# A change to a kernel

A Trainium2 kernel in raw Bass for eight cores. Each change is traced through the code before it is run; then its result is given, and at the end why.

## The inputs

From the reference program:

~~~python
kernel_name = 'mk_seq_preln_d1_jaxref_2048_41bc7e'
def setup_inputs(seed: int = 0):
    np.random.seed(seed)
    _w = jnp.asarray
    def _L0_attn_setup():
        import jax, jax.numpy as jnp
        import numpy as np
        B, S, DIM = (2, 2048, 2048)
        H, HD = (16, 128)
        WIN = 512
        ROPE_BASE = 10000.0
        INIT_STD = 0.02
        def _rope(x, cos, sin):
            x1 = x[..., 0::2]
            x2 = x[..., 1::2]
            c = cos[None, None]
            s = sin[None, None]
            r1 = x1 * c - x2 * s
            r2 = x1 * s + x2 * c
            return jnp.stack([r1, r2], axis=-1).reshape(x.shape)
        key = jax.random.key(seed)
        ks = jax.random.split(key, 5)
        x = jax.random.normal(ks[0], (B, S, DIM), dtype=jnp.float32)
        Wq = jax.random.normal(ks[1], (DIM, DIM), dtype=jnp.float32) * INIT_STD
        Wk = jax.random.normal(ks[2], (DIM, DIM), dtype=jnp.float32) * INIT_STD
        Wv = jax.random.normal(ks[3], (DIM, DIM), dtype=jnp.float32) * INIT_STD
        Wo = jax.random.normal(ks[4], (DIM, DIM), dtype=jnp.float32) * INIT_STD
        return {'x': x, 'Wq': Wq, 'Wk': Wk, 'Wv': Wv, 'Wo': Wo}
    _L0_attn_in = _L0_attn_setup()
    def _L0_ffn_setup():
        import jax, jax.numpy as jnp
        import numpy as np
        key = jax.random.key(seed)
        k1, k2, k3, k4, k5 = jax.random.split(key, 5)
        B, L, H, N = (2, 2048, 2048, 8192)
        x = jax.random.normal(k1, (B, L, H), dtype=jnp.float32)
        W0 = jax.random.normal(k2, (N, H), dtype=jnp.float32) * (1.0 / np.sqrt(H))
        bias0 = jax.random.normal(k3, (N,), dtype=jnp.float32) * 0.02
        W1 = jax.random.normal(k4, (H, N), dtype=jnp.float32) * (1.0 / np.sqrt(N))
        bias1 = jax.random.normal(k5, (H,), dtype=jnp.float32) * 0.02
        return {'x': x, 'W0': W0, 'bias0': bias0, 'W1': W1, 'bias1': bias1}
    _L0_ffn_in = _L0_ffn_setup()
    _d = {
        "L0_attn_x": _L0_attn_in["x"],
        "L0_attn_Wq": _L0_attn_in["Wq"],
        "L0_attn_Wk": _L0_attn_in["Wk"],
        "L0_attn_Wv": _L0_attn_in["Wv"],
        "L0_attn_Wo": _L0_attn_in["Wo"],
        "L0_ffn_W0": _L0_ffn_in["W0"],
        "L0_ffn_bias0": _L0_ffn_in["bias0"],
        "L0_ffn_W1": _L0_ffn_in["W1"],
        "L0_ffn_bias1": _L0_ffn_in["bias1"],
    }
    _x0 = _d["L0_attn_x"]
    _d["L0_attn_x"] = jax.random.normal(jax.random.fold_in(jax.random.key(seed), 1), (2, 8192, 2048), dtype=_x0.dtype)
    del _x0
    return _d
~~~

## The kernel

This version passes the check below. Parts that the changes do not touch are left out, as marked.

~~~python
import numpy as np
import ml_dtypes
from contextlib import ExitStack
import concourse.bass as bass
import concourse.mybir as mybir
from concourse.bass_utils import run_bass_kernel_spmd
F32 = mybir.dt.float32
F16 = mybir.dt.float16
BF16 = mybir.dt.bfloat16
AF = mybir.ActivationFunctionType
OP = mybir.AluOpType
AX = mybir.AxisListType
BF = ml_dtypes.bfloat16
B, S, D, H, HD, WIN = 2, 8192, 2048, 16, 128, 512
TOWN = 2048
CTX = TOWN + WIN
NI = D // 128
NT0 = CTX // 128
DFF = 8192
SCALE = float(HD) ** -0.5
NEGM = -1.0e9
EPS = 1e-5
DMA_SCRATCH = 16384
NPROJ = 224
NWO = 64
NQ = 4 * (NPROJ + NWO)
NSTEP = 256
NGRP = 64
NPAIR = 72
def item(i):
    u, r = divmod(i, 28)
    if r < 4:
        return u, 0, "kkvv"[r], r % 2
    b, r = divmod(r - 4, 6)
    return u, b + 1, "kkqqvv"[r], r % 2
def pair_of(i):
    u, r = divmod(i, 28)
    if r < 4:
        return 9 * u
    b, r = divmod(r - 4, 6)
    return 9 * u + 1 + 2 * b + r // 2
def step(s):
    u, r = divmod(s, 32)
    return u, 1 + r // 8, (r // 4) % 2, r % 4
def table(keys):
    t = {}
    for n, q in keys:
        t.setdefault(q, []).append(n)
    return t
S_KEY = [44 + (7 * s) // 2 + max(0, 16 - s // 4) for s in range(NSTEP)]
T_KEY = [k + 4 for k in S_KEY]
G_KEY = [T_KEY[4 * g + 3] + 5 for g in range(NGRP)]
V_KEY = [k + 3 for k in G_KEY]
PAIR_LAST = [i for i in range(NPROJ) if item(i)[2] != "v" and item(i)[3] == 1]
R_KEY = [4 * i + 10 for i in PAIR_LAST]
NTWO = 12
TR_KEY = ([-20, -15, -10, -5] + [4 * t for t in range(8)]
          + [32, 37, 42, 47, 52, 58, 64, 70])
TR_GAP = [0] * NTWO + [3] * (NT0 - NTWO)
def wq(t):
    return 4 * NPROJ + 16 * t
L2T_ITEM = [max(4 * t + 12, 20 + 2 * t) for t in range(8)]
L2T_KEY = [4 * (NPROJ + w) for w in L2T_ITEM]
T_S = table(enumerate(S_KEY))
T_T = table(enumerate(T_KEY))
T_G = table(enumerate(G_KEY))
T_V = table(enumerate(V_KEY))
T_M = table((s, k + 1) for s, k in enumerate(S_KEY))
T_X = table((s, k + 2) for s, k in enumerate(S_KEY))
T_N = table((s, k + 3) for s, k in enumerate(S_KEY))
T_O = table((g, k + 2) for g, k in enumerate(V_KEY))
T_OST = table((g, k + 3) for g, k in enumerate(V_KEY))
T_EV = table((i, 4 * i + 4) for i in range(NPROJ))
T_SW = table((r, 4 * i + 5) for r, i in enumerate(PAIR_LAST))
T_RM = table(enumerate(R_KEY))
T_RA = table((r, k + 1) for r, k in enumerate(R_KEY))
T_TR = [table((t, k + r * TR_GAP[t]) for t, k in enumerate(TR_KEY))
        for r in range(2)]
T_TE = [table((t, k + (2 if t < NTWO else 1 + 3 * r))
              for t, k in enumerate(TR_KEY)) for r in range(2)]
T_ST = table((t, k - 5) for t, k in enumerate(TR_KEY))
T_NM = table((t, k - 4) for t, k in enumerate(TR_KEY))
T_LN = table((t, k - 3) for t, k in enumerate(TR_KEY))
T_YA = table((w, 4 * (NPROJ + w) + 4) for w in range(NWO))
T_YS = table((w, 4 * (NPROJ + w) + 5) for w in range(NWO))
T_NM2 = table((t, wq(t) + 22) for t in range(16))
T_LN2 = table((t, wq(t) + 23) for t in range(16))
T_YST = table((t, wq(t) + 20) for t in range(16))
T_LST = table((t, wq(t) + 27) for t in range(16))
T_XL = table((t, max(wq(t) - 28, 0 if t == 0 else 4 * NPROJ + 1))
             for t in range(16))
T_LL = table((t, max(wq(t) + 28, L2T_KEY[t] - 12 if t < 2 else
                     L2T_KEY[t - 2] + 4)) for t in range(8))
T_L2T = table(enumerate(L2T_KEY))
T_L2E = table((t, k + 1) for t, k in enumerate(L2T_KEY))
T_TSUM = table([(0, L2T_KEY[7] + 4)])
Q0, Q1 = -26, NQ + 32
F2U = []
for _op in range(2):
    for _v in range(4):
        for _t in range(8):
            _p = 38 * _op + 8 * _v + (_t & ~1)
            if _op == 1 and _v == 0 and _t < 2:
                continue
            F2U.append((_op, _t, _p, 8))
# ... lines 106 to 108 left out
NPOS = 76
F2_FIRST = [min(u for u, (o, t, p, n) in enumerate(F2U) if p <= q < p + n)
            for q in range(NPOS)]
F2_LAST = [max(u for u, (o, t, p, n) in enumerate(F2U) if p <= q < p + n)
           for q in range(NPOS)]
F2_T0 = {(o, t): min(u for u, x in enumerate(F2U) if x[:2] == (o, t))
         for o in range(2) for t in range(8)}
F2_V0 = {(o, t): max(u for u, x in enumerate(F2U)
                     if x[:2] == (o, t) and x[2] - 38 * o < 8)
         for o in range(2) for t in range(8)}
F2_V1 = {(o, t): min(u for u, x in enumerate(F2U)
                     if x[:2] == (o, t) and x[2] - 38 * o >= 8)
         for o in range(2) for t in range(8)}
F2_T1 = {(o, t): max(u for u, x in enumerate(F2U) if x[:2] == (o, t))
         for o in range(2) for t in range(8)}
NW1 = 12
W1S_MID = table([(8, 1), (9, 1)] + [
    (q, F2_FIRST[q] - 2 + (q & 1)) for q in range(10, NPOS)
    if not 38 <= q < 46] + [(38, 30), (39, 30), (40, 31), (41, 31)])
W1S_END = table((q, 33) for q in range(42, 46))
def build_nc():
    nc = bass.Bass("TRN2", target_bir_lowering=False,
                   dynamic_dma_scratch_size=DMA_SCRATCH)
    def dram_in(name, shape, dtype=F32):
        return nc.dram_tensor(name, shape, dtype, kind="ExternalInput").ap()
    def dram_tmp(name, shape, dtype):
        return nc.dram_tensor(name, shape, dtype, kind="Internal").ap()
    x_ctx = dram_in("x_ctx", [CTX, D])
    wqkv = dram_in("wqkv", [8 * 3 * 4 * 128, 1024])
    wo_l = dram_in("wo_l", [4 * 128, 8192])
    w0_l = dram_in("w0_l", [16 * 128, 8192])
    w1_l = dram_in("w1_l", [64 * 128, 2048])
    bias0_t = dram_in("bias0_t", [128, 64])
    bias1_r = dram_in("bias1_r", [1, D])
    cc_in = dram_in("cc", [128, CTX], F16)
    ss_in = dram_in("ss", [128, CTX], F16)
    mrow_in = dram_in("mrow", [1, 128], BF16)
    one_in = dram_in("one", [1, 32], BF16)
    idh_in = dram_in("idh", [128, 128], F16)
    mgt_in = dram_in("mgt", [128, 128], F16)
    mle_in = dram_in("mle", [128, 128], F16)
    pm_in = dram_in("pm", [128, 128], mybir.dt.uint8)
    o_sp = dram_tmp("o_sp", [4 * 128, 16 * 512], F16)
    y_sp = dram_tmp("y_sp", [TOWN, D], F32)
    l2_sp = dram_tmp("l2_sp", [TOWN, D], F16)
    g_sp = dram_tmp("g_sp", [8 * 128, 32 * 896], F16)
    out = nc.dram_tensor("out", [TOWN, D], F32, kind="ExternalOutput").ap()
    FB = (nc.sbuf_base + 31) // 32 * 32
    def at(name, shape, dt, off):
        return nc.alloc_sbuf_tensor_at(name, shape, dt, offset=FB + off)
    ln1T = [at(f"ln1T{b}", [128, 8192], F16, 16384 * b) for b in range(5)]
    wb = [[at(f"wb{j}{k}", [128, 4096], F16, 81920 + 24576 * j + 8192 * n)
           for n, k in enumerate("kvq")] for j in range(2)]
    xb = [at(f"xb{j}", [128, D], F32, 106496 + 8192 * j) for j in range(3)]
    kr = [at(f"kr{b}", [128, 1024], F16, 131072 + 2048 * b) for b in range(5)]
    vr = [at(f"vr{b}", [128, 1024], F16, 141312 + 2048 * b) for b in range(5)]
    qr = [at(f"qr{b}", [128, 1024], F16, 151552 + 2048 * b) for b in range(4)]
    ccs = at("ccs", [128, CTX], F16, 159744)
    sss = at("sss", [128, CTX], F16, 164864)
    pb = [at(f"pb{j}", [128, 512], F16, 169984 + 1024 * j) for j in range(4)]
    pt = [at(f"pt{j}", [128, 2048], F16, 174080 + 4096 * j) for j in range(2)]
    ptb = [at(f"ptb{j}", [128, 512], F16, 182272 + 1024 * j) for j in range(2)]
    ost = [at(f"ost{j}", [128, 512], F16, 184320 + 1024 * j) for j in range(4)]
    eb = [at(f"er{j}", [128, 1024], F16, 190464 + 2048 * j) for j in range(3)]
    es = [at(f"es{j}", [128, 1024], F16, 196608 + 2048 * j) for j in range(3)]
    lnb = [at(f"lnb{j}", [128, D], F16, 202752 + 4096 * j) for j in range(2)]
    wo = [at(f"wo{c}", [128, 8192], F16, 16384 * c) for c in range(4)]
    oT = [at("oT0", [128, 8192], F16, 81920), at("oT1", [128, 8192], F16, 114688)]
    yb = [at(f"yb{j}", [128, D], F32, o) for j, o in
          enumerate((98304, 106496, 65536, 73728))]
    xop = [at("xop0", [128, 7 * 4096], F16, 131072),
           at("xop1", [128, 7 * 4096], F16, 0)]
    w0r = [at(f"w0r{j}", [128, 16 * 512], F16, 81920 + 16384 * j)
           for j in range(3)]
    w0s = [at("w0s0", [128, 3 * 1024], F16, 196608),
           at("w0s1", [128, 3 * 1024], F16, 57344)]
    ts1 = at("ts1", [128, 512], F32, 63488)
    tac = at("tac", [128, 512], F32, 65536)
    tcc = at("tcc", [128, 512], F32, 67584)
    gst = [at("gst0", [128, 4 * 896], F16, 69632),
           at("gst1", [128, 4 * 896], F16, 202752)]
    l2b = [at(f"l2b{j}", [128, D], F16, 188416 + j * 4096) for j in range(2)]
    b1t = at("b1t", [128, D], F32, 73728)
    aq = [at("aq0", [128, 8 * 896], F16, 114688),
          at("aq1", [128, 8 * 896], F16, 81920)]
    w1s = [at(f"w1s{j}", [128, 7 * 512], F16, o) for j, o in enumerate(
        [131072 + 7168 * j for j in range(8)] + [96256, 103424, 196608, 203776])]
    ebuf = [at(f"eb{j}", [128, 2048], F32, 8192 * (j - 1) if j else 188416)
            for j in range(8)]
    qa = [at(f"qa{j}", [128, 512], F32, 57344 + 2048 * j) for j in range(8)]
    idh = at("idh_s", [128, 128], F16, 210944)
    mgt = at("mgt_s", [128, 128], F16, 211200)
    mle = at("mle_s", [128, 128], F16, 211456)
    pm = at("pm_s", [128, 128], mybir.dt.uint8, 211712)
    mrow = at("mrow_s", [1, 128], BF16, 211840)
    one = at("one_s", [1, 32], BF16, 212096)
    bias0_s = at("bias0_s", [128, 64], F32, 212160)
    stats = at("stats", [128, 48], F32, 212416)
    sm = at("sm", [128, 28], F32, 212608)
    aggr, rstd, nmr = sm[:, 0:4], sm[:, 4:6], sm[:, 6:8]
    rstdl, nmean, eps_t = sm[:, 8:10], sm[:, 10:12], sm[:, 12:13]
    sums, nmax, rec = sm[:, 16:20], sm[:, 20:24], sm[:, 24:28]
    ctx = ExitStack()
    with ctx:
        pk = ctx.enter_context(nc.psum_tensor("pk", [128, 3072], F32))
        ptr = [ctx.enter_context(nc.psum_tensor(f"ptr{j}", [128, 1024], F16))
               for j in range(2)]
        fs = {n: ctx.enter_context(nc.semaphore(n)) for n in (
            "sCst", "sRec", "sEps", "sTab", "sMsk", "sBn", "sAg", "sRs", "sNm", "sLn", "sTr",
            "sTe0", "sTe1", "sItem", "sEv", "sRm", "sRope", "sS", "sPc",
            "sMax", "sExp", "sNorm", "sG", "sPV", "sO", "sYe",
            "sL2T", "sXeD", "sXeA", "sXt", "sB0", "sW0S", "sF1P", "sF1E",
            "sF1A", "sGsum", "sGst0", "sGst1", "sA0", "sA1", "sW1S", "sF2P",
            "sF2E", "sB1L", "sYb", "sFin")}
        def sems(name, n):
            return [ctx.enter_context(nc.semaphore(f"{name}{j}"))
                    for j in range(n)]
        sPT = sems("sPT", 4)
        sX, sXp = sems("sX", 3), sems("sXp", 3)
        sWK, sWV, sWQ = sems("sWK", 2), sems("sWV", 2), sems("sWQ", 2)
        sSw, sOst, sOT, sWo = sems("sSw", 3), sems("sOst", 4), sems("sOT", 2), sems("sWo", 4)
        sXw, sYs, sLs, sLL = sems("sXw", 4), sems("sYs", 4), sems("sLs", 2), sems("sLL", 2)
        sW0L, sW1L = sems("sW0L", 3), sems("sW1L", NW1)
        sY, sOut = sems("sY", 8), sems("sOut", 8)
        def sc_bank(s):
            return pk[:, (s % 2) * 512:(s % 2) * 512 + 512]
        def dg_part(s):
            return pk[:, 1024 + (s % 4) * 128:1024 + (s % 4) * 128 + 128]
        def pj_bank(i):
            c = (3, 5)[i % 2] * 512
            return pk[:, c:c + 512]
        pv_bank = pk[:, 2048:2560]
        def tr_bank(t, r):
            return ptr[1 if r == 1 and t < NTWO else 0]
        def pe_transpose(tn, t, r):
            if r == 0:
                tn.wait_ge(fs["sLn"], t + 1)
                if t == 0:
                    tn.wait_ge(fs["sCst"], 16)
            if t < NTWO:
                if t >= 1:
                    tn.wait_ge(fs["sTe1" if r else "sTe0"], t)
            elif r == 1:
                tn.wait_ge(fs["sTe0"], t + 1)
            else:
                tn.wait_ge(fs["sTe0"], t)
                tn.wait_ge(fs["sTe1"], t)
            ins = None
            for j in range(8):
                ins = tn.transpose(
                    tr_bank(t, r)[:, j * 128:(j + 1) * 128],
                    lnb[t % 2][:, (8 * r + j) * 128:(8 * r + j + 1) * 128],
                    idh[:])
            ins.then_inc(fs["sTr"], 1)
        def pe_proj(tn, i, q):
            u, b, kind, half = item(i)
            w = wb[u % 2]["kvq".index(kind)]
            if q == 0:
                if i >= 2:
                    tn.wait_ge(fs["sEv"], i - 1)
                if half == 0 and b <= 1:
                    ws = {"k": sWK, "v": sWV, "q": sWQ}[kind]
                    if (b == 0) == (kind != "q"):
                        tn.wait_ge(ws[u % 2], 64 * (u // 2 + 1))
# ... lines 273 to 275 left out
            bank = pj_bank(i)
            ins = None
            if kind == "v":
                tt, k0 = divmod(q, 2)
# ... lines 280 to 294 left out
        def pe_wo(tn, w, q):
# ... lines 296 to 306 left out
            bank = pj_bank(NPROJ + w)
            ins = None
            for h in range(4 * q, 4 * q + 4):
                o = h * 512 + (t % 4) * 128
                ins = tn.matmul(bank, oT[b % 2][:, o:o + 128],
                                wo[c][:, h * 512:(h + 1) * 512],
                                start=(h == 0), stop=(h == 15))
            if q == 3:
                ins.then_inc(fs["sItem"], 1)
        def pe_scores(tn, s):
            u, b, h, qc = step(s)
            r = 9 * u + 2 * b
            if s % 8 == 0:
                tn.wait_ge(fs["sRope"], r + 1)
            if s == 0:
                tn.wait_ge(fs["sMsk"], 5 * 16)
            if s >= 2:
                tn.wait_ge(fs["sExp"], s - 1)
            bank = sc_bank(s)
            q = qr[b - 1][:, h * 512 + qc * 128:h * 512 + (qc + 1) * 128]
            n1 = 512 - 128 * qc
            k0, k1 = h * 512 + qc * 128, h * 512
            if b == 1:
                tn.matmul(bank[:, 0:n1], mrow[:, :],
                          one[:, :].unsqueeze(1).broadcast_to([1, n1 // 32, 32]),
                          start=True, stop=False)
            tn.matmul(bank[:, 0:n1], q, kr[b - 1][:, k0:k0 + n1],
                      start=(b > 1), stop=True)
            if qc > 0:
                tn.matmul(bank[:, n1:512], q, kr[b][:, k1:k1 + 128 * qc],
                          start=True, stop=True)
            if s >= 1:
                tn.wait_ge(fs["sPc"], s)
            tn.matmul(dg_part(s), q, kr[b][:, k0:k0 + 128],
                      start=True, stop=True).then_inc(fs["sS"], 1)
        def pe_pv(tn, g):
            u, b, h, _ = step(4 * g)
            tn.wait_ge(fs["sG"], 2 * g + 2)
            if g >= 1:
                tn.wait_ge(fs["sO"], g)
            if h == 0:
                tn.wait_ge(fs["sEv"], 28 * u + 6 * b + 4)
            ins = None
            for qc in range(4):
                for j in range(5):
                    kt = qc + j
                    v = vr[b - 1 + kt // 4]
                    c = (kt % 4) * 256 + h * 128
                    if j < 4:
                        p = pt[g % 2][:, qc * 512 + j * 128:
                                      qc * 512 + (j + 1) * 128]
                    else:
                        p = ptb[g % 2][:, qc * 128:(qc + 1) * 128]
                    ins = tn.matmul(pv_bank[:, qc * 128:(qc + 1) * 128],
                                    v[:, c:c + 128], p,
                                    start=(j == 0), stop=(j == 4))
            ins.then_inc(fs["sPV"], 1)
        def act_rstd(sc, n):
            j = n % 2
            sc.wait_ge(fs["sNm"], n + 1)
            sc.activation(rstdl[:, j:j + 1], aggr[:, 2 * j + 1:2 * j + 2],
                          AF.Ln, bias=eps_t).then_inc(fs["sRs"], 1)
            sc.wait_ge(fs["sRs"], 3 * n + 1)
            sc.activation(rstd[:, j:j + 1], rstdl[:, j:j + 1], AF.Exp,
                          scale=-0.5).then_inc(fs["sRs"], 1)
            sc.wait_ge(fs["sRs"], 3 * n + 2)
            sc.activation(nmr[:, j:j + 1], nmean[:, j:j + 1], AF.Identity,
                          scale=rstd[:, j:j + 1]).then_inc(fs["sRs"], 1)
            sc.wait_ge(fs["sRs"], 3 * n + 3)
        def act_norm(sc, t):
            act_rstd(sc, t)
            if t >= 2:
                sc.wait_ge(fs["sTr"], 2 * t - 2)
            sc.activation(lnb[t % 2][:], xb[t % 3][:], AF.Identity,
                          scale=rstd[:, t % 2:t % 2 + 1],
                          bias=nmr[:, t % 2:t % 2 + 1]).then_inc(fs["sLn"], 1)
        def ln1_dst(t, r):
            b, j = divmod(t, 4)
            return ln1T[b][:, :].rearrange("p (k c) -> p k c", k=16)[
                :, 8 * r:8 * r + 8, j * 128:(j + 1) * 128]
        def act_tevac(sc, t):
            sc.wait_ge(fs["sTr"], 2 * t + 2)
            sc.copy(ln1_dst(t, 1), tr_bank(t, 1)[:, :].rearrange(
                "p (k c) -> p k c", k=8)).then_inc(fs["sTe1"], 1)
        def act_item(sc, i):
            u, b, kind, half = item(i)
            sc.wait_ge(fs["sItem"], i + 1)
            if kind == "v":
                if u >= 1:
                    sc.wait_ge(fs["sPV"], 8 * (u - 1) + min(2 * b + 2, 8))
                dst = vr[b][:, half * 512:(half + 1) * 512]
                sc.copy(dst, pj_bank(i)).then_inc(fs["sEv"], 1)
            else:
                r = pair_of(i)
                if r >= 3:
                    sc.wait_ge(fs["sRope"], r - 2)
                dst = eb[r % 3][:, half * 512:(half + 1) * 512]
                sc.activation(dst, pj_bank(i), AF.Copy,
                              scale=SCALE if kind == "q" else 1.0
                              ).then_inc(fs["sEv"], 1)
        def act_exp(sc, s):
            sc.wait_ge(fs["sMax"], s + 1)
            if s >= 4:
                sc.wait_ge(sPT[s % 4], 16 * (s // 4))
            j = s % 4
            sc.activation(pb[j][:], sc_bank(s), AF.Exp,
                          bias=nmax[:, j:j + 1], accum_out=sums[:, j:j + 1]
                          ).then_inc(fs["sExp"], 1)
        def act_out(sc, g):
            sc.wait_ge(fs["sPV"], g + 1)
            if g >= 4:
                sc.wait_ge(sOst[g % 4], 16 * (g // 4))
            sc.copy(ost[g % 4][:], pv_bank).then_inc(fs["sO"], 1)
        def act_norm2(sc, t):
            act_rstd(sc, NT0 + t)
            if t >= 2:
                sc.wait_ge(sLs[t % 2], 16 * (t // 2))
            sc.activation(lnb[t % 2][:], yb[t % 4][:], AF.Identity,
                          scale=rstd[:, t % 2:t % 2 + 1],
                          bias=nmr[:, t % 2:t % 2 + 1]).then_inc(fs["sLn"], 1)
        def dve_stats(v, n, k, src):
            if k == 0 and n >= 2:
                v.wait_ge(fs["sLn"], n - 1)
            c = (n % 2) * 24 + k * 6
            v.bn_stats(stats[:, c:c + 6], src).then_inc(fs["sBn"], 1)
        def dve_chain(v, n):
            j = n % 2
            v.wait_ge(fs["sBn"], 4 * n + 4)
            v.bn_aggr(aggr[:, 2 * j:2 * j + 2], stats[:, 24 * j:24 * j + 24]
                      ).then_inc(fs["sAg"], 1)
            v.wait_ge(fs["sAg"], n + 1)
            v.tensor_scalar(nmean[:, j:j + 1], aggr[:, 2 * j:2 * j + 1],
                            -1.0, None, OP.mult).then_inc(fs["sNm"], 1)
        def dve_tevac(v, t):
            v.wait_ge(fs["sTr"], 2 * t + 1)
            v.tensor_copy(ln1_dst(t, 0), ptr[0][:, :].rearrange(
                "p (k c) -> p k c", k=8)).then_inc(fs["sTe0"], 1)
        def rope_cols(r):
            u, n = divmod(r, 9)
            b = (n + 1) // 2
            return u, b, n > 0 and n % 2 == 0
        def dve_rope_mul(v, r):
            u, b, isq = rope_cols(r)
            v.wait_ge(sSw[r % 3], 32 * (r // 3 + 1))
            if r == 0:
                v.wait_ge(fs["sTab"], 32)
            e = eb[r % 3][:, :].rearrange("p (h c) -> p h c", h=2)
            w = es[r % 3][:, :].rearrange("p (h c) -> p h c", h=2)
            cb = ccs[:, b * 512:(b + 1) * 512].unsqueeze(1).broadcast_to(
                [128, 2, 512])
            sb = sss[:, b * 512:(b + 1) * 512].unsqueeze(1).broadcast_to(
                [128, 2, 512])
            v.tensor_tensor(w, w, sb, OP.mult).then_inc(fs["sRm"], 1)
            v.tensor_tensor(e, e, cb, OP.mult).then_inc(fs["sRm"], 1)
        def dve_rope_add(v, r):
            u, b, isq = rope_cols(r)
            v.wait_ge(fs["sRm"], 2 * r + 2)
            if u >= 1:
                n = 8 * b if isq else min(8 * b + 8, 32)
                v.wait_ge(fs["sS"], 32 * (u - 1) + n)
            dst = qr[b - 1] if isq else kr[b]
            v.tensor_tensor(dst[:], eb[r % 3][:], es[r % 3][:], OP.add
                            ).then_inc(fs["sRope"], 1)
        def dve_merge(v, s):
            v.wait_ge(fs["sS"], s + 1)
            bank = sc_bank(s)
            v.copy_predicated(bank[:, 0:128], pm[:], dg_part(s)
                              ).then_inc(fs["sPc"], 1)
        def dve_max(v, s):
            v.wait_ge(fs["sPc"], s + 1)
            v.tensor_reduce(nmax[:, s % 4:s % 4 + 1], sc_bank(s), AX.X, OP.max,
                            negate=True).then_inc(fs["sMax"], 1)
        def dve_pnorm(v, s):
            j = s % 4
            v.wait_ge(fs["sExp"], s + 1)
            v.reciprocal(rec[:, j:j + 1], sums[:, j:j + 1]
                         ).then_inc(fs["sRec"], 1)
            v.wait_ge(fs["sRec"], s + 1)
            v.tensor_scalar(pb[j][:], pb[j][:], rec[:, j:j + 1], None,
                            OP.mult).then_inc(fs["sNorm"], 1)
        def dve_tri(v, g):
            for qc in range(4):
                v.wait_ge(sPT[qc], 16 * (g + 1))
            src = pt[g % 2][:, :].rearrange("p (q c) -> p q c", q=4)[:, :, 0:128]
            dst = ptb[g % 2][:, :].rearrange("p (q c) -> p q c", q=4)
            le = mle[:, :].unsqueeze(1).broadcast_to([128, 4, 128])
            gt = mgt[:, :].unsqueeze(1).broadcast_to([128, 4, 128])
            v.tensor_tensor(dst, src, le, OP.mult).then_inc(fs["sG"], 1)
            v.wait_ge(fs["sG"], 2 * g + 1)
            v.tensor_tensor(src, src, gt, OP.mult).then_inc(fs["sG"], 1)
        def dve_yadd(v, w):
            t, c = divmod(w, 4)
            v.wait_ge(fs["sItem"], NPROJ + w + 1)
            if c == 0:
                v.wait_ge(sXw[t % 4], 16 * (t // 4 + 1))
            y = yb[t % 4][:, c * 512:(c + 1) * 512]
            v.tensor_tensor(y, y, pj_bank(NPROJ + w), OP.add
                            ).then_inc(fs["sYe"], 1)
        def dve_ystat(v, w):
            t, c = divmod(w, 4)
            v.wait_ge(fs["sYe"], w + 1)
            dve_stats(v, NT0 + t, c, yb[t % 4][:, c * 512:(c + 1) * 512])
        def sp_swap(s, r):
            s.wait_ge(fs["sEv"], PAIR_LAST[r] + 1)
            s.dma_start(es[r % 3][0:64, :], eb[r % 3][64:128, :]
                        ).then_inc(sSw[r % 3], 16)
            s.dma_start(es[r % 3][64:128, :], eb[r % 3][0:64, :]
                        ).then_inc(sSw[r % 3], 16)
        def sp_ptrans(sp, s):
            g, qc = divmod(s, 4)
            sp.wait_ge(fs["sNorm"], s + 1)
            if qc == 0 and g >= 2:
                sp.wait_ge(fs["sPV"], g - 1)
            sp.dma_start_transpose(
                pt[g % 2][:, qc * 512:(qc + 1) * 512].rearrange(
                    "p (j c) -> p j c", j=4),
                pb[s % 4][:]).then_inc(sPT[qc], 16)
        def sp_ostore(s, g):
            u, b, h, _ = step(4 * g)
            s.wait_ge(fs["sO"], g + 1)
            c = (2 * u + h) * 512
            s.dma_start(o_sp[(b - 1) * 128:b * 128, c:c + 512], ost[g % 4][:]
                        ).then_inc(sOst[g % 4], 16)
        def pool_oload(s, b, part):
            g = (48 if part == 0 else 56) + 2 * (b - 1)
            for gg in (g, g + 1):
                s.wait_ge(sOst[gg % 4], 16 * (gg // 4 + 1))
            if part == 0:
                s.wait_ge(fs["sItem"], (196, 224, 240, 256)[b - 1])
            c0, c1 = (0, 14 * 512) if part == 0 else (14 * 512, 8192)
            s.dma_start(oT[(b - 1) % 2][:, c0:c1],
                        o_sp[(b - 1) * 128:b * 128, c0:c1]
                        ).then_inc(sOT[(b - 1) % 2], 16)
        def sp_xload(s, t):
            if t < 4:
                s.wait_ge(fs["sItem"], 196 if t == 0 else 224)
            else:
                s.wait_ge(sYs[t % 4], 16 * (t // 4))
                s.wait_ge(fs["sLn"], NT0 + t - 3)
            s.dma_start(yb[t % 4][:],
                        x_ctx[WIN + t * 128:WIN + (t + 1) * 128, :]
                        ).then_inc(sXw[t % 4], 16)
        def sp_ystore(s, t):
            s.wait_ge(fs["sYe"], 4 * t + 4)
            s.dma_start(y_sp[t * 128:(t + 1) * 128, :], yb[t % 4][:]
                        ).then_inc(sYs[t % 4], 16)
        def sp_l2store(s, t):
            s.wait_ge(fs["sLn"], NT0 + t + 1)
            s.dma_start(l2_sp[t * 128:(t + 1) * 128, :], lnb[t % 2][:]
                        ).then_inc(sLs[t % 2], 16)
        def load_l2(s, t):
            s.wait_ge(sLs[t % 2], 16 * (t // 2 + 1))
            if t < 2:
                s.wait_ge(fs["sRope"], NPAIR)
            else:
                s.wait_ge(fs["sL2T"], 2 * (t - 1))
            s.dma_start(l2b[t % 2][:], l2_sp[t * 128:(t + 1) * 128, :]
                        ).then_inc(sLL[t % 2], 16)
        def bank(u, which):
            c = ((u % 2) * 3 + "XYZ".index(which)) * 512
            return pk[:, c:c + 512]
        def xblk(tp, blk):
            return xop[tp][:, blk * 4096:(blk + 1) * 4096]
        B11, B12, B21, B22, T1, T2, T4 = range(7)
        T3 = B12
        def w0raw(u, kh, nh):
            g = u // 2
            return w0r[g % 3][:, :].rearrange(
                "p (k n) -> p k n", n=512)[
                :, kh * 8:(kh + 1) * 8,
                (u % 2) * 256 + nh * 128:(u % 2) * 256 + (nh + 1) * 128]
        def w0sum(u, i):
            return w0s[u % 2][:, i * 1024:(i + 1) * 1024].rearrange(
                "p (k n) -> p k n", n=128)
        def gblk(u, blk):
            return gst[u % 2][:, :].rearrange(
                "p (i b c) -> p i b c", b=7, c=128)[:, :, blk, :]
        A11, A12, A21, A22, S1, S2, S4 = range(7)
        S3 = A21
        def w1blk(pos, blk, n=1):
            return w1s[pos % NW1][:, blk * 512:(blk + n) * 512]
        def eacc(t8, i, n=1):
            return ebuf[t8][:, i * 512:(i + n) * 512]
        C11, C12, C21, C22 = range(4)
        gv = g_sp.rearrange("(t p) (m c) -> t p m c", p=128, c=896)
        yv = y_sp.rearrange("(g h i p) o -> g i p h o", g=2, h=2, i=4)
        ov = out.rearrange("(g h i p) o -> g i p h o", g=2, h=2, i=4)
        def a_parts(u):
            return 1 if F2U[u][2] % 38 + F2U[u][3] <= 32 else 2
        def load_a(s, u):
            op, t8, p0, nk = F2U[u]
            st = (p0 - 38 * op) % 32
            sm = fs["sA0" if u % 2 == 0 else "sA1"]
            dst = aq[u % 2][:, :].rearrange("p (m c) -> p m c", c=896)
            n1 = min(nk, 32 - st)
            s.dma_start(dst[:, 0:n1, :],
                        gv[t8, :, st:st + n1, :]).then_inc(sm, 16)
            if n1 < nk:
                s.dma_start(dst[:, n1:nk, :],
                            gv[t8, :, 0:nk - n1, :]).then_inc(sm, 16)
        def a_count(u):
            return 16 * sum(a_parts(w) for w in range(u % 2, u + 1, 2))
        def load_y(s, op, t8):
            s.dma_start(
                ebuf[t8][:, 0:2048].rearrange("p (h o) -> p h o", h=2),
                yv[t8 // 4, t8 % 4, :, :, op * 1024:(op + 1) * 1024]
            ).then_inc(sY[t8], 16)
        def store_o(s, op, t8):
            s.wait_ge(fs["sFin"], 3 * (8 * op + t8 + 1))
            s.dma_start(
                ov[t8 // 4, t8 % 4, :, :, op * 1024:(op + 1) * 1024],
                ebuf[t8][:, 0:2048].rearrange("p (h o) -> p h o", h=2)
            ).then_inc(sOut[t8], 16)
        def load_w1(g, pos):
            op, k = divmod(pos, 38)
            m = op * 32 + k % 32
            g.dma_start(w1blk(pos, 0, 4), w1_l[m * 128:(m + 1) * 128, :]
                        ).then_inc(sW1L[pos % NW1], 16)
        def load_w0(g, gi, kq):
            n = gi % 16
            g.dma_start(w0r[gi % 3][:, kq * 4096:(kq + 1) * 4096],
                        w0_l[n * 128:(n + 1) * 128, kq * 4096:(kq + 1) * 4096]
                        ).then_inc(sW0L[gi % 3], 16)
        def y_bias(g, op, t8):
            g.wait_ge(fs["sF2E"], 7 * (F2_V0[op, t8] + 1))
            y = ebuf[t8][:, 0:2048].rearrange("p (h o) -> p h o", h=2)
            g.tensor_tensor(
                y, y, b1t[:, op * 1024:(op + 1) * 1024].unsqueeze(1
                                                ).broadcast_to([128, 2, 1024]),
                OP.add).then_inc(fs["sYb"], 1)
        def l2_transpose(tn, t):
            tn.wait_ge(sLL[t % 2], 16 * (t // 2 + 1))
            for r in range(2):
                if t >= 1:
                    tn.wait_ge(fs["sXeD" if r == 0 else "sXeA"], t)
                ins = None
                for jj in range(8):
                    ic = 8 * r + jj
# ... lines 645 to 649 left out
        def f1_prod(tn, u, which, first, lhs, rhs_blk, last):
            tp = u // 32
            ins = None
            for k in range(8):
                ins = tn.matmul(
                    bank(u, which), lhs[:, k, :],
                    xblk(tp, rhs_blk)[:, k * 512:(k + 1) * 512],
                    start=(first and k == 0), stop=(k == 7),
                    skip_group_check=not first)
            ins.then_inc(fs["sF1P"], 1)
        def f1_unit(tn, u):
# ... lines 661 to 665 left out
            if u == 1:
                tn.wait_ge(fs["sYe"], NWO)
                tn.wait_ge(fs["sO"], NGRP)
            if u == 32:
                tn.wait_ge(fs["sXt"], 8)
# ... lines 671 to 686 left out
        def f2_prod(tn, u, which, first, ablk, bblk, last):
            op, t8, p0, nk = F2U[u]
            ins = None
            for k in range(nk):
                c = k * 896 + ablk * 128
                ins = tn.matmul(
                    bank(u, which), aq[u % 2][:, c:c + 128],
                    w1blk(p0 + k, bblk),
                    start=(first and k == 0), stop=(k == nk - 1),
                    skip_group_check=not first)
            ins.then_inc(fs["sF2P"], 1)
        def f2_unit(tn, u):
# ... lines 699 to 719 left out
            f2_prod(tn, u, "Y", False, S4, B22, True)
        def f1_gelu(sc, u, blk_, src, n):
            sc.activation(gblk(u, blk_),
                          src.rearrange("p (i c) -> p i c", c=128),
                          AF.Gelu, bias=bias0_s[:, n:n + 1]
                          ).then_inc(fs["sF1A"], 1)
        def x_evac_a(sc, t):
            sc.wait_ge(fs["sL2T"], 2 * t + 2)
            sc.copy(x_dst(t, 1), ptr[1][:, :].rearrange(
                "p (k c) -> p k c", k=8)).then_inc(fs["sXeA"], 1)
        def x_dst(t, r):
            tp, tt = divmod(t, 8)
            b = (B11, B12, B21, B22)[2 * r + tt // 4]
            c = (tt % 4) * 128
            return xblk(tp, b).rearrange(
                "p (k s) -> p k s", k=8)[:, :, c:c + 128]
# ... lines 736 to 767 left out
        def x_evac_v(v, t):
            v.wait_ge(fs["sL2T"], 2 * t + 1)
            v.tensor_copy(x_dst(t, 0), ptr[0][:, :].rearrange(
                "p (k c) -> p k c", k=8)).then_inc(fs["sXeD"], 1)
# ... lines 772 to 802 left out
        def f2_evac(v, u):
# ... lines 804 to 815 left out
            else:
                if u == F2_V1[op, t8]:
                    v.wait_ge(fs["sYb"], 8 * op + t8 + 1)
                v.tensor_add(q, q, bank(u, "X")).then_inc(fs["sF2E"], 1)
            for i, (pe, acc, bk) in enumerate((
                    (2, C21, "Y"), (3, C22, "Z"), (4, C11, "X"),
                    (5, C22, "Y"), (6, C21, "Z"), (7, C12, "Y"))):
# ... lines 823 to 837 left out
        with nc.Block() as blk:
            @blk.sync
            def _(s):
# ... lines 841 to 869 left out
                for u in range(NU1):
# ... lines 871 to 881 left out
                    ).then_inc(fs["sGst0" if u % 2 == 0 else "sGst1"], 16)
                    if u >= 60 and u < 62:
                        s.wait_ge(fs["sGst0"], 16 * 28)
                        s.wait_ge(fs["sGst1"], 16 * 28)
# ... lines 886 to 896 left out
            def _(g):
                def load_w(u, k, sm):
                    for kg in range(4):
                        n = ((u * 3 + "kvq".index(k)) * 4 + kg) * 128
                        g.dma_start(
                            wb[u % 2]["kvq".index(k)][
                                :, kg * 1024:(kg + 1) * 1024],
                            wqkv[n:n + 128, :]).then_inc(sm[u % 2], 16)
                def load_x(t):
                    g.wait_ge(fs["sLn"], t - 2)
                    g.dma_start(xb[t % 3][:], x_ctx[t * 128:(t + 1) * 128, :]
                                ).then_inc(sXp[t % 3], 16)
                load_w(0, "k", sWK)
                load_w(0, "v", sWV)
                for t in range(3, NT0):
                    load_x(t)
                    if t == 5:
                        load_w(0, "q", sWQ)
                g.wait_ge(fs["sLn"], NT0)
                for u in range(1, 8):
                    if u >= 2:
# ... lines 918 to 933 left out
                load_w0(g, 0, 1)
                g.wait_ge(fs["sLn"], NT0 + 13)
                g.wait_ge(sYs[0], 64)
                load_w0(g, 1, 0)
                g.wait_ge(fs["sLn"], NT0 + 14)
                g.wait_ge(sYs[1], 64)
                load_w0(g, 1, 1)
# ... lines 941 to 991 left out
            def _(sc):
                sc.wait_ge(fs["sEps"], 1)
                for q in range(Q0, Q1):
# ... lines 995 to 1006 left out
                    for t in T_L2E.get(q, ()):
                        if t == 0:
                            sc.wait_ge(fs["sRope"], NPAIR)
                            sc.wait_ge(fs["sPV"], NGRP)
                        x_evac_a(sc, t)
                sc.wait_ge(fs["sB0"], 16)
                for u in range(NU1):
# ... lines 1014 to 1023 left out
                    if u == 1:
                        sc.wait_ge(sLs[0], 16 * 8)
                        sc.wait_ge(sLs[1], 16 * 8)
                    if u >= 2:
                        sc.wait_ge(fs["sGst0" if u % 2 == 0 else "sGst1"],
# ... lines 1029 to 1045 left out
                for u in range(NU2):
# ... lines 1047 to 1049 left out
                    for op in range(2):
                        for t8 in range(8):
                            if u == F2_T1[op, t8]:
                                store_o(sc, op, t8)
                            if op == 0 and u == F2_T1[op, t8] + 1:
                                sc.wait_ge(sOut[t8], 16)
                                load_y(sc, 1, t8)
            @blk.vector
            def _(v):
                v.memset(eps_t, EPS).then_inc(fs["sEps"], 1)
                for q in range(Q0, Q1):
# ... lines 1061 to 1086 left out
                    for t in T_NM2.get(q, ()):
                        dve_chain(v, NT0 + t)
                    for t in T_L2E.get(q, ()):
                        if t == 0:
                            v.wait_ge(fs["sPV"], NGRP)
                        x_evac_v(v, t)
                    if q in T_TSUM:
# ... lines 1094 to 1099 left out
                v.wait_ge(fs["sItem"], NPROJ + NWO)
                v.wait_ge(fs["sLn"], NT0 + 15)
                v.wait_ge(sYs[2], 64)
                for u in range(NU1):
# ... lines 1104 to 1125 left out
                    v.tensor_add(tac[:], tac[:], bank(u, "Z")
                                 ).then_inc(fs["sF1E"], 1)
                    if u >= 48 and u % 2 == 0:
                        f2_wsum(v, (u - 48) // 2)
                    v.wait_ge(fs["sF1P"], 7 * u + 7)
# ... lines 1131 to 1136 left out
def _host_prep(inputs):
# ... lines 1138 to 1149 left out
    def unit_cols(wt):
        return wt.reshape(4, 4, 128, 8, 256).transpose(3, 0, 2, 1, 4).reshape(
            8, 4, 128, 1024)
# ... lines 1153 to 1165 left out
    idh = np.eye(128, dtype=np.float16)
    rr, cc_ = np.arange(128)[:, None], np.arange(128)[None, :]
    mgt = (rr > cc_).astype(np.float16)
    mle = (rr <= cc_).astype(np.float16)
    pm = (cc_ <= rr).astype(np.uint8)
    one = np.ones((1, 32), dtype=BF)
    def per_core_inputs(core):
# ... lines 1173 to 1182 left out
        inv = (1.0 / (10000.0 ** (np.arange(0, HD, 2, dtype=np.float32) / HD))
               ).astype(np.float32)
        fr = pos[None, :] * inv[:, None]
        c64 = np.cos(fr).astype(np.float32)
        s64 = np.sin(fr).astype(np.float32)
# ... lines 1188 to 1195 left out
def kernel(**inputs):
    in_maps = _host_prep(inputs)
    nc = build_nc()
    res = run_bass_kernel_spmd(nc, in_maps, core_ids=list(range(8)))
    x = np.asarray(inputs["L0_attn_x"])
    full = np.empty((B, S, D), dtype=np.float32)
    for c in range(8):
        b, q = c // 4, c % 4
        full[b, q * TOWN:(q + 1) * TOWN, :] = res.results[c]["out"]
    return full
~~~

## The check

Each version is built for the chip and then run in the instruction-level simulator with its race detector on. The run must end, and the outputs must be finite and agree with the reference within bounds. A version can fail by a data race, a semaphore race, a deadlock, NaN or inf, wrong values, a read of memory that it has not written, or a refusal by the build. The simulator fills memory that was never written with NaN and refuses most reads of bytes that still belong to an earlier tile.

## Change 1, to the kernel above

~~~diff
--- before.py
+++ after.py
@@ -49,7 +49,7 @@
     return t
 S_KEY = [44 + (7 * s) // 2 + max(0, 16 - s // 4) for s in range(NSTEP)]
 T_KEY = [k + 4 for k in S_KEY]
-G_KEY = [T_KEY[4 * g + 3] + 5 for g in range(NGRP)]
+G_KEY = [T_KEY[4 * g + 3] + 16 for g in range(NGRP)]
 V_KEY = [k + 3 for k in G_KEY]
 PAIR_LAST = [i for i in range(NPROJ) if item(i)[2] != "v" and item(i)[3] == 1]
 R_KEY = [4 * i + 10 for i in PAIR_LAST]
@@ -165,13 +165,16 @@
     qr = [at(f"qr{b}", [128, 1024], F16, 151552 + 2048 * b) for b in range(4)]
     ccs = at("ccs", [128, CTX], F16, 159744)
     sss = at("sss", [128, CTX], F16, 164864)
-    pb = [at(f"pb{j}", [128, 512], F16, 169984 + 1024 * j) for j in range(4)]
-    pt = [at(f"pt{j}", [128, 2048], F16, 174080 + 4096 * j) for j in range(2)]
+    pb = [at(f"pb{j}", [128, 512], F16, o) for j, o in enumerate(
+        (169984, 171008, 172032, 173056, 208896, 209920))]
+    pt = [at(f"pt{j}", [128, 2048], F16, o)
+          for j, o in enumerate((174080, 178176, 204800))]
     ptb = [at(f"ptb{j}", [128, 512], F16, 182272 + 1024 * j) for j in range(2)]
     ost = [at(f"ost{j}", [128, 512], F16, 184320 + 1024 * j) for j in range(4)]
     eb = [at(f"er{j}", [128, 1024], F16, 190464 + 2048 * j) for j in range(3)]
     es = [at(f"es{j}", [128, 1024], F16, 196608 + 2048 * j) for j in range(3)]
     lnb = [at(f"lnb{j}", [128, D], F16, 202752 + 4096 * j) for j in range(2)]
+    lna = [at(f"lna{j}", [128, D], F16, 196608 + 4096 * j) for j in range(2)]
     wo = [at(f"wo{c}", [128, 8192], F16, 16384 * c) for c in range(4)]
     oT = [at("oT0", [128, 8192], F16, 81920), at("oT1", [128, 8192], F16, 114688)]
     yb = [at(f"yb{j}", [128, D], F32, o) for j, o in
@@ -223,7 +226,7 @@
         def sems(name, n):
             return [ctx.enter_context(nc.semaphore(f"{name}{j}"))
                     for j in range(n)]
-        sPT = sems("sPT", 4)
+        sPT = sems("sPT", 6)
         sX, sXp = sems("sX", 3), sems("sXp", 3)
         sWK, sWV, sWQ = sems("sWK", 2), sems("sWV", 2), sems("sWQ", 2)
         sSw, sOst, sOT, sWo = sems("sSw", 3), sems("sOst", 4), sems("sOT", 2), sems("sWo", 4)
@@ -353,7 +356,7 @@
                     v = vr[b - 1 + kt // 4]
                     c = (kt % 4) * 256 + h * 128
                     if j < 4:
-                        p = pt[g % 2][:, qc * 512 + j * 128:
+                        p = pt[g % 3][:, qc * 512 + j * 128:
                                       qc * 512 + (j + 1) * 128]
                     else:
                         p = ptb[g % 2][:, qc * 128:(qc + 1) * 128]
@@ -406,10 +409,12 @@
                               ).then_inc(fs["sEv"], 1)
         def act_exp(sc, s):
             sc.wait_ge(fs["sMax"], s + 1)
-            if s >= 4:
-                sc.wait_ge(sPT[s % 4], 16 * (s // 4))
+            if s == 4:
+                sc.wait_ge(fs["sTr"], 2 * NT0)
+            if s >= 6:
+                sc.wait_ge(sPT[s % 6], 16 * (s // 6))
             j = s % 4
-            sc.activation(pb[j][:], sc_bank(s), AF.Exp,
+            sc.activation(pb[s % 6][:], sc_bank(s), AF.Exp,
                           bias=nmax[:, j:j + 1], accum_out=sums[:, j:j + 1]
                           ).then_inc(fs["sExp"], 1)
         def act_out(sc, g):
@@ -417,11 +422,17 @@
             if g >= 4:
                 sc.wait_ge(sOst[g % 4], 16 * (g // 4))
             sc.copy(ost[g % 4][:], pv_bank).then_inc(fs["sO"], 1)
+        def l2_src(t):
+            return (lna if t < 4 else lnb)[t % 2]
         def act_norm2(sc, t):
             act_rstd(sc, NT0 + t)
             if t >= 2:
                 sc.wait_ge(sLs[t % 2], 16 * (t // 2))
-            sc.activation(lnb[t % 2][:], yb[t % 4][:], AF.Identity,
+            if t == 0:
+                sc.wait_ge(fs["sRope"], NPAIR)
+            if t == 4:
+                sc.wait_ge(fs["sPV"], NGRP)
+            sc.activation(l2_src(t)[:], yb[t % 4][:], AF.Identity,
                           scale=rstd[:, t % 2:t % 2 + 1],
                           bias=nmr[:, t % 2:t % 2 + 1]).then_inc(fs["sLn"], 1)
         def dve_stats(v, n, k, src):
@@ -482,12 +493,13 @@
             v.reciprocal(rec[:, j:j + 1], sums[:, j:j + 1]
                          ).then_inc(fs["sRec"], 1)
             v.wait_ge(fs["sRec"], s + 1)
-            v.tensor_scalar(pb[j][:], pb[j][:], rec[:, j:j + 1], None,
+            v.tensor_scalar(pb[s % 6][:], pb[s % 6][:], rec[:, j:j + 1], None,
                             OP.mult).then_inc(fs["sNorm"], 1)
         def dve_tri(v, g):
             for qc in range(4):
-                v.wait_ge(sPT[qc], 16 * (g + 1))
-            src = pt[g % 2][:, :].rearrange("p (q c) -> p q c", q=4)[:, :, 0:128]
+                s = 4 * g + qc
+                v.wait_ge(sPT[s % 6], 16 * (s // 6 + 1))
+            src = pt[g % 3][:, :].rearrange("p (q c) -> p q c", q=4)[:, :, 0:128]
             dst = ptb[g % 2][:, :].rearrange("p (q c) -> p q c", q=4)
             le = mle[:, :].unsqueeze(1).broadcast_to([128, 4, 128])
             gt = mgt[:, :].unsqueeze(1).broadcast_to([128, 4, 128])
@@ -515,12 +527,14 @@
         def sp_ptrans(sp, s):
             g, qc = divmod(s, 4)
             sp.wait_ge(fs["sNorm"], s + 1)
-            if qc == 0 and g >= 2:
-                sp.wait_ge(fs["sPV"], g - 1)
+            if s == 8:
+                sp.wait_ge(fs["sTr"], 2 * NT0)
+            if qc == 0 and g >= 3:
+                sp.wait_ge(fs["sPV"], g - 2)
             sp.dma_start_transpose(
-                pt[g % 2][:, qc * 512:(qc + 1) * 512].rearrange(
+                pt[g % 3][:, qc * 512:(qc + 1) * 512].rearrange(
                     "p (j c) -> p j c", j=4),
-                pb[s % 4][:]).then_inc(sPT[qc], 16)
+                pb[s % 6][:]).then_inc(sPT[s % 6], 16)
         def sp_ostore(s, g):
             u, b, h, _ = step(4 * g)
             s.wait_ge(fs["sO"], g + 1)
@@ -552,7 +566,7 @@
                         ).then_inc(sYs[t % 4], 16)
         def sp_l2store(s, t):
             s.wait_ge(fs["sLn"], NT0 + t + 1)
-            s.dma_start(l2_sp[t * 128:(t + 1) * 128, :], lnb[t % 2][:]
+            s.dma_start(l2_sp[t * 128:(t + 1) * 128, :], l2_src(t)[:]
                         ).then_inc(sLs[t % 2], 16)
         def load_l2(s, t):
             s.wait_ge(sLs[t % 2], 16 * (t // 2 + 1))
~~~

### Trace

**Step 1. Hunks in order.**
- `G_KEY` offset goes from 5 to 16. `V_KEY`, `T_G`, `T_V`, `T_O` and `T_OST` move 11 positions later.
- `pb` grows to six buffers; the new ones are at 208896 and 209920. `pt` grows to three; the new one is at 204800. New `lna` sits at 196608 and 200704.
- `sPT` goes from 4 to 6 semaphores.
- `pe_pv` reads `pt[g % 3]`; `ptb` stays at `g % 2`.
- `act_exp` uses `pb[s % 6]`, waits on `sPT[s % 6]`, and waits on `sTr` at s = 4.
- `act_norm2` writes `l2_src(t)` (`lna` for t < 4, else `lnb`), with new waits at t = 0 and t = 4.
- `dve_pnorm` uses `pb[s % 6]`; `sums`, `rec` and `nmax` stay at `s % 4`.
- `dve_tri` waits on the six-way `sPT` and uses `pt[g % 3]`.
- `sp_ptrans` waits for `sTr` at s = 8, and for `sPV` >= g-2 from g = 3.
- `sp_l2store` reads `l2_src(t)`.

**Step 2. Byte map (offsets from FB).** `pt[2]` is 204800–208896, `pb[4]` 208896–209920, `pb[5]` 209920–210944; `idh` starts at 210944, so the end fits. `lnb[0]` is 202752–206848 and `lnb[1]` 206848–210944, so the three new buffers alias `lnb`. `lna[0]` is 196608–200704, `lna[1]` 200704–204800. `es` is 196608–202752, so `lna` aliases `es`. `lna[1]` also shares 202752–204800 with `lnb[0]`. That last overlap is carried to step 8.

**Step 3. Delayed PV and deadlock.** Does a v item on ACT wait for a PV that now sits behind it? `V_KEY[g]` is `S_KEY[4g+3] + 23`, and the wait is `sPV` >= `8 * (u - 1) + min(2 * b + 2, 8)`.
- u = 1, b = 0: last needed g = 1, s = 7, S = 44+24+15 = 83, V = 106; ACT position 4·30+4 = 124.
- u = 1, b = 3: g = 7, s = 31, S = 44+108+9 = 161, V = 184; ACT position 4·48+4 = 196.
- u = 7, b = 3: g = 55, s = 223, S = 824, V = 847; ACT position 4·216+4 = 868.

PV comes first each time. The last PV, g = 63, is at 936+23 = 959. `x_evac_a(0)` and `x_evac_v(0)` wait for it at 977. For the first output block, g = 57 has V = 875 and its store is at 878, before `pe_wo` begins at 896. No cycle shows.

**Step 4. `pb` and `sPT`.** `exp` s writes `pb[s % 6]` after `sPT[s % 6]` >= 16·(s//6). For s = 6 that is 16, meaning transpose 0 landed; for s = 255, index 3, 672 = 42 completions, through s = 249. Transpose s+6 cannot issue before exp s+6, which waits for transpose s, so each semaphore has only one DMA in flight. `dve_tri` g = 1 waits on s = 4..7: indices 4, 5 at 16 and 0, 1 at 32. The counts agree.

Aliasing with `lnb`: exp 4 waits `sTr` >= 40, two for each of the 20 tiles, so every LN1 transpose has read `lnb`. It sits at 75; the last PE transposes are at 70 and 73, so the wait can be met. `sp_ptrans` at s = 8 has the same wait before the first write to `pt[2]`.

**Step 5. Four-slot `sums`, `rec`, `nmax`.** Exp s+4 formerly followed transpose s; now it follows only s-2. Can it overwrite `sums` before reciprocal s reads it? Exp s+4 needs `dve_max(s+4)`, later in DVE order than `dve_pnorm(s)`, which blocked on `sRec` >= s+1. The reciprocal had therefore completed. `rec` is read and rewritten by DVE; between tensor_scalar s and reciprocal s+4 stand later reciprocals whose `sRec` is awaited in that queue, and the Trainium skill describes DVE as strict FIFO with its pipe draining between ops. `nmax` s+4 follows scores s+4, which wait for `sExp` >= s+3. No fault here.

**Step 6. `pt` and `ptb`.** Transpose g waits for `sPV` >= g-2, so PV g-3 is complete, matching three `pt` slots. `ptb` still has two: can `dve_tri(g+2)` overwrite it during PV g? The SP wait now covers only PV g-1. But tri g+2 needs transpose 4g+11, hence scores 4g+11, at `S_KEY[4g+3]` plus at least 26. PV g is at plus 23, earlier on PE. The skill's PSUM page says matmuls start and complete in program order, so `sS` of those scores implies PV g has finished. The PE loop body is left out, but its tables fix the positions. `ptb` is ordered.

**Step 7. `lna` against `es` and later users.** `act_norm2(0)` is at 919 and waits `sRope` >= 72; the last rope add is at 895. All swaps into `es` and all reads of it are over. For t = 2 and t = 3, `sLs[t % 2]` >= 16 covers stores 0 and 1, which used the same `lna` slot. `w0s[0]` at 196608 is written in code partly left out; no claim is made on it.

**Step 8. Crossing from `lna` to `lnb` at t = 4.** Store 3 is `sp_l2store(3)`: it reads `lna[1]`, 200704–204800, and signals `sLs[1]`. Then `act_norm2(4)` writes `lnb[0]`, 202752–206848. The shared 2048 bytes per partition need store 3 complete before that write. The waits of `act_norm2(4)`:
- `sNm` >= 25, from the statistics of yb tile 4.
- `sc.wait_ge(sLs[t % 2], 16 * (t // 2))` is `sLs[0]` >= 32: stores 0 and 2 only.
- `if t == 4: sc.wait_ge(fs["sPV"], NGRP)`: protects `pt[2]`, not `lna[1]`.

`sLs[1]` >= 32 is first awaited on ACT by `act_norm2(5)`, after the write.

**Step 9. Any indirect order?** Store 3 is issued at 896+48+27 = 971 and norm 4 stands at 983. Issue on SP is not completion, and the DMA page of the skill states that only the completion semaphore tells that a DMA has finished. The statistics of tile 4 need `sItem`, `sXw[0]` and `sYe`; `sp_xload(4)`, at 932, waits `sYs[0]` and `sLn` >= 21. `load_l2(3)` does wait for `sLs[1]` >= 32, but it is at 984+4 = 988, and its transposes and evacuations begin at 1000. The evacuations that ACT and DVE meet before 983 are for t = 0 only (977), which needs store 0. No printed chain carries store 3's completion to norm 4.

Before the change, tiles 3 and 4 used `lnb[1]` and `lnb[0]`, which are disjoint, so the parity wait was enough. The aliasing is new.

**Step 10. Weighing.** Deadlock, `pb`, `pt`, `ptb` and statistics slots close. The remaining fault is an unordered DMA read of `lna[1]` against the ACT write of `lnb[0]` in bytes 202752–204800. It stands on every schedule as a missing order, whether or not the store happens to finish in time; altered values would follow only on an unlucky timing. The forecast is a data race found by the detector at norm 4.

Verdict before the run: it fails with a data race (chance of passing: 5 in 100).

### Result

The version failed with a data race.

~~~text
RaceCondition: Single-core race (core 0)
WRITE(lnb0_94) without proper synchronization with prior op READ(lna1_97) that updates sLs1 to 32, but this WRITE only waited on sLs1 >= 16. The prior op is SDMA packets on HWDGE queue of SP (qSPDynamicHW) engines 0,1,2,3,4,5,6,7,8,9,10,11,12,13,14,15 (#491 on engine 0).
Prior Instruction I-1130 :  SP DMACopy out=[dt.float16@l2_sp_set+786432:[[2048, 128], [1, 2048]]] in=[dt.float16@lna1_97_set:[[2048, 128], [1, 2048]]] queue=qSPDynamicHW mode=Copy oob_is_err=True cce_op=AluOpType.bypass single_packet=False ant_dge_precooked=True  update:S[sLs1]+=16
Current Instruction I-21776 : ACT Activation out=[dt.float16@lnb0_94_set:[[2048, 128], [1, 2048]]] in=[dt.float32@yb0_104_set:[[2048, 128], [1, 2048]], dt.float32@sm_161_set+6:[[28, 128], [1, 1]], dt.float32@sm_161_set+4:[[28, 128], [1, 1]], 0] func=ActivationFunctionType.Identity  update:S[sLn]++1
~~~

## Trying a fix

Steps 8 and 9 found this fault: `lnb0_94` is the write of `act_norm2(4)`, and row offset 786432 = 384·2048 identifies the prior `lna1_97` read as store 3. The required count is `sLs1` 32; ACT had waited only for 16. A wait at t = 4 supplies it.

~~~diff
--- before.py
+++ after.py
@@ -433,4 +433,5 @@
             if t == 4:
                 sc.wait_ge(fs["sPV"], NGRP)
+                sc.wait_ge(sLs[1], 32)
             sc.activation(l2_src(t)[:], yb[t % 4][:], AF.Identity,
                           scale=rstd[:, t % 2:t % 2 + 1],
~~~

Count 32 on `sLs[1]` includes stores 1 and 3, so both `lna[1]` reads finish before `lnb[0]` is written. Store 3 stands at 971 and needs only norm 3 at 967, ahead of norm 4 at 983, so no cycle appears. Store 5 follows norm 5, later on ACT, so its increment is ordered after the wait. The remaining risk is a hidden overlap of `w0s` or `gst` with the new buffers in left-out lines. Chance of passing: 88 in 100.

The patched version passed the check.

The run confirms that the wait for 32 on `sLs[1]` closes the reported race, and no fault hidden behind it showed; the patched version was not run on a chip. The patch cures the fault and keeps the whole change, giving up only the overlap of store 3 with norm 4. Swapping the two `lna` buffers in `l2_src` would put tile 2 in `lna[1]`, under the wait on `sLs[0]`; no run tested that. The forecast named `w0s` and `gst` in left-out lines only as a risk.

## Why change 1 failed

The rule is on the DMA page of the Trainium skill: only the full completion count shows that a DMA has finished. Before the change all tiles used `lnb`, so tiles 3 and 4 had disjoint buffers and a wait by parity was enough. In the failing version the order is missing on a chip too, so a late store could write bytes of tile 4 into row block 3 of `l2_sp`; how often was not measured.

The trace in hindsight. Steps 8 and 9 decided it, and both hold: the shared 2048 bytes, and no chain from the completion of store 3 to norm 4. The positions 971, 983 and 988 hold when recounted. Step 7 set `w0s[0]` aside and step 6 leaned on an omitted PE loop; both were marked. Step 9's search for another path was limited to printed lines. The patched version, which keeps all else, clears the doubts over `ptb`, the four-slot statistics and deadlock for the simulator only.

To carry over. When a buffer set that rotates by parity switches to another set overlapping it at an offset, check at the switch which old slot each new slot overlaps: the parity semaphore may cover the wrong one.
